# A change to a kernel

A Trainium2 kernel in raw Bass. Each change is traced through the code before it is run; then its result is given, and at the end why.

## The inputs

From the reference program:

~~~python
kernel_name = 'mk_conv_attn_hybrid_d4_conv_nchw128_r4_25f6aa'
~~~

The reference program's inputs, by name, type and shape:

~~~text
x: float32 [16, 32, 16, 16]
L0_conv_w_theta: float32 [4, 32]
L0_conv_w_phi: float32 [4, 32]
L0_conv_w_g: float32 [16, 32]
L0_conv_w_o: float32 [32, 16]
L0_conv_gamma: float32 [1]
L1_conv_gamma: float32 [32]
L1_conv_beta: float32 [32]
L1_conv_W_in: float32 [128, 32]
L1_conv_conv_w: float32 [64, 1, 4]
L1_conv_conv_b: float32 [64]
L1_conv_W_x: float32 [34, 64]
L1_conv_W_dt: float32 [64, 2]
L1_conv_b_dt: float32 [64]
L1_conv_A_log: float32 [64, 16]
L1_conv_D_skip: float32 [64]
L1_conv_W_out: float32 [32, 64]
L1_conv_W_p: float32 [32, 32]
L1_conv_b_p: float32 [32]
L1_conv_s1: float32 [1]
L1_conv_s2: float32 [1]
L2_attn_Wq: float32 [256, 32]
L2_attn_Wk: float32 [256, 32]
L2_attn_Wv: float32 [256, 32]
L2_attn_Wu: float32 [32, 256]
L2_attn_bu: float32 [32]
L2_ffn_router_w: float32 [32, 8]
L2_ffn_router_b: float32 [8]
L2_ffn_expert_w: float32 [8, 32, 32]
L2_ffn_expert_b: float32 [8, 32]
L3_attn_edge_index: int32 [2, 1048576]
L3_attn_edge_values: float32 [1048576]
L3_attn_positions: float32 [65536, 3]
L3_attn_qkv_w: float32 [32, 96]
L3_attn_qkv_b: float32 [96]
L3_attn_proj_w: float32 [32, 32]
L3_attn_proj_b: float32 [32]
L3_attn_gate_w: float32 [4, 1]
L3_attn_gate_b: float32 [4]
L3_ffn_ffn_w1: float32 [33, 19, 32, 128]
L3_ffn_ffn_b1: float32 [33, 19, 128]
L3_ffn_ffn_w2: float32 [33, 19, 128, 32]
L3_ffn_ffn_b2: float32 [33, 19, 32]
L3_ffn_wq: float32 [33, 19, 32, 32]
L3_ffn_wk: float32 [33, 19, 32, 32]
L3_ffn_wv: float32 [33, 19, 32, 32]
L3_ffn_wo: float32 [33, 19, 32, 32]
L3_ffn_attn_mask: bool [33, 19]
L3_ffn_ffn_mask: bool [33, 19]
~~~

## The kernel

This version passes the check below. Parts that the changes do not touch are left out, as marked.

~~~python
from contextlib import ExitStack
from itertools import islice
import concourse.bass as bass
from concourse import mybir
ALU = mybir.AluOpType
ACT = mybir.ActivationFunctionType
F32 = mybir.dt.float32
BF16 = mybir.dt.bfloat16
I32 = mybir.dt.int32
U32 = mybir.dt.uint32
U8 = mybir.dt.uint8
AX_X = mybir.AxisListType.X
AX_XY = mybir.AxisListType.XY
P = 128
C = 32
G = P // C
J = 4
N = 256
NT = J * N
HALF = 512
# ... lines 21 to 23 left out
def hybrid_kernel(nc, a, out):
    with ExitStack() as ctx:
        def sb(name, shape, dt=F32):
            return ctx.enter_context(nc.sbuf_tensor(name, shape, dt))
        def sem(name):
            return ctx.enter_context(nc.semaphore(name))
        ps = ctx.enter_context(nc.psum_tensor("ps", [P, 8, HALF], F32))
        def bank(k, n=1):
            return ps[:, k:k + n, :].rearrange("p a b -> p (a b)")
# ... lines 33 to 73 left out
        parts = late[0:BC, 0:J * HALF].bitcast(BF16)
# ... lines 75 to 77 left out
        work = sb("work", [P, 23 * NT])
        def area(at, n):
            return work[:, at * NT:(at + n) * NT]
# ... lines 81 to 104 left out
        x2 = sb("x2", [P, J, N + TAPS - 1])
        dA = sb("dA", [P, 2, NT])
        dBu = sb("dBu", [P, 2, NT])
        hst = sb("hst", [P, 2, NT])
        h_buf = [hst[:, 0, :], hst[:, 1, :], area(22, 1)]
        hC = sb("hC", [P, 2, NT])
        b_sb = sb("b_sb", [P, 2, NT])
        b_buf = [b_sb[:, 0, :], b_sb[:, 1, :], dA[:, 0, :], dA[:, 1, :]]
        b_rows = area(0, 1)
        b_dram = nc.dram_tensor("b_rows_all", [J, 2 * S, NT], F32, kind="Internal").ap()
        bn6 = sb("bn6", [P, J, 6])
        bn2 = sb("bn2", [P, J, 2])
        rs4 = sb("rs4", [P, J])
        H2 = 8
        WT = N // C
        wq2 = sb("wq2", [C, H2, C])
        wk2 = sb("wk2", [C, H2, C])
        wv2 = sb("wv2", [C, H2, C])
        wu_nat = sb("wu_nat", [C, H2 * C])
        wu_t = sb("wu_t", [C, H2 * C])
        w_km = sb("w_km", [P, H2, P])
        w_vu = sb("w_vu", [P, H2 * C])
        b_u = sb("b_u", [P, 1])
        band = sb("band", [P, 3, C])
        older, upto, after = band[:, 0, :], band[:, 1, :], band[:, 2, :]
# ... lines 130 to 144 stand in the diff
        rb_row = sb("rb_row", [1, G, E2])
        eb_bd = x2[0:G * E2, 0, 0:P]
        gate_t = area(13, 1)[0:G * E2, :]
        rank = sb("rank", [P, E2])
        TT = 2 * J
        lg = area(16, 1)[:, 0 * N:1 * N].rearrange("p (t e) -> p t e", e=E2)
        sel_a = area(16, 1)[:, 1 * N:2 * N].rearrange("p (t e) -> p t e", e=E2)
        sel_b = area(16, 1)[:, 2 * N:3 * N].rearrange("p (t e) -> p t e", e=E2)
        gate = area(16, 1)[:, 3 * N:4 * N].rearrange("p (t e) -> p t e", e=E2)
        top1 = sb("top1", [P, TT * G])
        top2 = sb("top2", [P, TT * G])
        mix = [area(14 + k, 1) for k in range(2)]
        EDGES = a["L3_attn_edge_values"].shape[0]
        EF = EDGES // P
        NCH = 4
        EC = EF // NCH
        SEG = 256
        SLOTS = 48
        CELLS = N * C
        CHUNK = 16
        GW = CHUNK
        SYMBOL = 6
        SPACE = SYMBOL + 1
        PLANES = 4
        flat2 = lambda t: t[:, :, :].rearrange("p a b -> p (a b)")
        e_row = [area(9 + 4 * k, 2).bitcast(I32) for k in range(3)] + [flat2(dA).bitcast(I32)]
        e_col = [area(11 + 4 * k, 2).bitcast(I32) for k in range(3)] + [flat2(dBu).bitcast(I32)]
# ... lines 172 to 174 left out
        k_a = hC[:, 1, SEG:2 * SEG].bitcast(I32)
        k_b = hC[:, 1, 2 * SEG:3 * SEG].bitcast(I32)
        k_key = hC[:, 1, 3 * SEG:4 * SEG].bitcast(I32)
        seg_bits = b_sb[:, 1, 0:SEG].bitcast(I32)
        top48 = b_sb[:, 1, SEG:SEG + SLOTS]
        d_a = b_sb[:, 1, 320:320 + SLOTS].bitcast(I32)
        d_b = b_sb[:, 1, 384:384 + SLOTS].bitcast(I32)
        d_c = b_sb[:, 1, 448:448 + SLOTS].bitcast(I32)
        d_row = b_sb[:, 1, 512:512 + SLOTS].bitcast(I32)
        d_col = b_sb[:, 1, 576:576 + SLOTS].bitcast(I32)
# ... lines 185 to 189 left out
        weight = sb("weight", [P, 1], I32)
        p_base = sb("p_base", [P, 2], I32)
# ... lines 192 to 198 left out
        inv_i = hC[:, 1, 0:G * 2 * C].rearrange("p (g c) -> p g c", g=G).bitcast(I32)
        symbols = hC[:, 1, G * 2 * C:G * 2 * C * PLANES].rearrange("p (g k c) -> p g k c", g=G, c=2 * C)
        g_row = dBu[:, 0, 0:GW].bitcast(I32)
        g_col = dBu[:, 1, 0:GW].bitcast(I32)
        g_x = hC[:, 0, SLOTS * C // 2:SLOTS * C // 2 + GW].bitcast(I32)
        g_u = hC[:, 0, SLOTS * C // 2 + GW:SLOTS * C // 2 + 2 * GW]
        over = sb("over", [P, 2])
        over_i = sb("over_i", [1, 1], I32)
# ... lines 207 to 229 left out
        added = work[:, 0:BL * G * KN].rearrange("p (b g k) -> p b g k", g=G, k=KN)
        k3 = work[:, 6 * NT:6 * NT + J * BL * G * KN].rearrange("p (s g k) -> p s g k", g=G, k=KN)
# ... lines 232 to 234 left out
        s3 = [work[:, (14 + 2 * k) * NT:(14 + 2 * k) * NT + G * BL * KN] for k in range(2)]
# ... lines 236 to 250 left out
        p4 = area(8, 1)[:, 0:HALF]
        pt4 = area(9, 1)[:, 0:HALF]
        y4 = area(10, 1)
        w4 = area(11, 1)[:, 0:4 * C].rearrange("p (k c) -> p k c", c=C)
        w1_4 = area(11, 1)[:, HALF:HALF + F]
        w2_4 = area(11, 1)[:, HALF + F:HALF + F + C]
        b1_4 = area(11, 1)[:, HALF + F + C:HALF + F + C + 1]
        b2_4 = area(11, 1)[:, HALF + F + C + 8:HALF + F + C + 9]
# ... lines 259 to 278 left out
        ctrl = sb("ctrl", [1, 1], I32)
# ... lines 280 to 343 left out
        qm_sb = sem("qm_sb")
        s2_ps = sem("s2_ps")
        v2_ps = sem("v2_ps")
        s2_read = sem("s2_read")
        v2_sb = sem("v2_sb")
# ... lines 349 to 354 left out
        o2_ps = sem("o2_ps")
# ... lines 356 to 475 left out
                    a["L2_ffn_expert_w"].rearrange("e d c -> d e c")
                yield eb_bd[E2 * g:E2 * g + E2, C * g:C * g + C], a["L2_ffn_expert_b"]
        n_ex = 16 * len(list(load_experts()))
        def load_w3():
            col = lambda v: v.rearrange("(c o) -> c o", o=1)
            qkv, qkv_b = a["L3_attn_qkv_w"], a["L3_attn_qkv_b"]
            hd = C // H3
            for g in range(G):
                r = slice(C * g, C * g + C)
                yield w_q3[r, r], qkv[:, 0:C]
                yield w_k3[r, r], qkv[:, C:2 * C]
                yield w_p3[r, r], a["L3_attn_proj_w"]
                yield b_q3[r, :], col(qkv_b)[0:C, :]
                yield b_k3[r, :], col(qkv_b)[C:2 * C, :]
                yield b_p3[r, :], col(a["L3_attn_proj_b"])
                for h in range(H3):
                    c = slice(2 * C + hd * h, 2 * C + hd * h + hd)
                    yield w_v3[r, h, hd * h:hd * h + hd], qkv[:, c]
                h, c = g, slice(2 * C + hd * g, 2 * C + hd * g + hd)
                yield b_v3[C * h + hd * h:C * h + hd * h + hd, :], col(qkv_b)[c, :]
                yield gate_w3[r, :], broadcast_rows(a["L3_attn_gate_w"][h, :], C)
                yield gate_b3[r, :], broadcast_rows(a["L3_attn_gate_b"][h:h + 1], C)
        n_w3 = 16 * len(list(load_w3()))
        n_w2 = 16 * len(list(load_w2()))
# ... lines 500 to 506 stand in the diff
            return dst, src if copies == 1 else broadcast_rows(src, copies)
        def load_attention_step(at):
            for k, name in enumerate(("wq", "wk", "wv", "wo")):
                yield step_weight(w4[:, k, :], name, at)
        def step_vector(name, at, copies):
            src = a["L3_ffn_" + name].rearrange("b o x -> (b o) x")[bass.ds(at, 1), :].rearrange("o x -> x o")
            return src if copies == 1 else broadcast_rows(src, copies)
        N_STEP = 16 * 4
        def step_flags(eng, active):
            code = eng.snap(active, min_val=0, max_val=4 * STEPS + 3)
            return code, code & 1, (code >> 1) & 1
        ATTN_PE = 3 + 3 * B
        ATTN_ACT = 3 + B
        ATTN_DVE = 2 + 3 * B
        FFN_PE = G + 1
        FFN_ACT = 3
        FIND, AFTER = 5, 3
        LINKS = 2 + FIND + AFTER
        FFN_DVE = 2
        def hold(eng, s_, value):
            eng.wait_ge(s_, value)
            eng.sem_inc(loop_passed, 1)
        def chained(eng, chain):
            count = [0]
# ... lines 531 to 535 left out
        def weigh_planes(eng, k, q):
            r = slice(CHUNK * q, CHUNK * (q + 1))
            return eng.tensor_tensor(plane_hot[k],
                                     col_hot[:, r, :].unsqueeze(2).to_broadcast([P, CHUNK, PLANES, C]),
                                     weighed[:, r, :].unsqueeze(3).to_broadcast([P, CHUNK, PLANES, C]),
                                     ALU.mult)
        def half(h):
            return slice(h * HALF, (h + 1) * HALF)
# ... lines 544 to 632 left out
        def _(pool):
# ... lines 634 to 636 left out
            nc.gpsimd.memset(zero_bf[:, :], 0.0)
            nc.gpsimd.memset(idle_bf[:, :], 0.0).then_inc(filled, 1)
# ... lines 639 to 651 left out
            link(nc.gpsimd.iota(ops_at[:, :].bitcast(I32), pattern=[[1, NOPS]], base=0, channel_multiplier=0))
# ... lines 653 to 703 left out
            nc.gpsimd.tensor_copy(pick_state[:, :, :, :],
                                  diag[0:BC, :].rearrange("p (v n) -> p n v", v=2).unsqueeze(3)
                                  .to_broadcast([BC, S, 2, 64])).then_inc(w_rows_sb, 1)
            pool.wait_ge(w1_dve, 1)
            for v, w in ((0, w_in1), (1, w_in2)):
                last = nc.gpsimd.tensor_tensor(w_taps[:, v, :, :],
                                               w[:, 0:64].unsqueeze(1).to_broadcast([P, TAPS, 64]),
# ... lines 711 to 717 left out
            for h in range(G):
                r = slice(C * h, C * h + C)
                link(nc.gpsimd.affine_select(out=older[r, :], in_=older[r, :], compare_op=ALU.is_gt,
                                             fill=0.0, base=0, pattern=[[1, C]], channel_multiplier=-1))
                link(nc.gpsimd.affine_select(out=upto[r, :], in_=upto[r, :], compare_op=ALU.is_ge,
                                             fill=0.0, base=0, pattern=[[1, C]], channel_multiplier=-1))
                link(nc.gpsimd.affine_select(out=after[r, :], in_=after[r, :], compare_op=ALU.is_gt,
# ... lines 725 to 769 left out
                if i >= 1:
                    gather(i - 1)
            gather(J * S - 1)
            assert J * S == 2 * C
            pool.wait_ge(x_new, 2 * 2)
            nc.gpsimd.memset(xpad[:, :, 0:C], 0.0).then_inc(filled, 1)
            nc.gpsimd.memset(eb_bd, 0.0)
            nc.gpsimd.memset(e_bd, 0.0).then_inc(filled, 1)
            pool.wait_ge(over_sb, 1)
            more = pool.value_load(over_i[0:1, 0:1], min_val=0, max_val=P)
            with pool.If(more > 0):
                pool.wait_ge(gathered, 16 * 2 * C)
                with pool.Fori(0, EDGES // (P * GW)) as t:
                    for k, dst in ((0, g_row), (1, g_col)):
                        src = a["L3_attn_edge_index"][k, :].rearrange("(t p f) -> t p f", p=P, f=GW)
                        nc.gpsimd.dma_start(dst, src[bass.ds(t, 1), :, :].rearrange(
                            "o p f -> (o p) f")).then_inc(gen_in, 16)
                    pool.wait_ge(gen_done, t + 1)
                    pool.sem_inc(loop_passed, 1)
                pool.wait_ge(tab_dve, 2)
                for i in range(2 * C):
                    gather(i, gathered_again)
                pool.wait_ge(gathered_again, 16 * 2 * C)
            pairs = lambda s: s.rearrange("p (s k) -> p s k", k=C)
# ... lines 794 to 817 stand in the diff
            pool.wait_ge(hit_sb, 1)
            for k in range(2):
                nc.gpsimd.dma_start(bias_dram[k, :].rearrange("(s p c) -> p s c", s=2, c=C),
                                    hit[:, :, k, :]).then_inc(bias_out, 16)
            pool.wait_ge(bias_out, 32)
            for h in range(H3):
                for k, dst in ((0, wgt), (1, msk)):
                    nc.gpsimd.dma_start(dst[C * h:C * h + C, :, 0:C],
                                        bias_dram[k, :].rearrange("(b q c) -> q b c", b=BL, c=C)
                                        ).then_inc(bias_in, 16)
            pool.wait_ge(x_new, 2 * 3)
            link(nc.gpsimd.iota(code_base, pattern=[[-4 * NOPS, NB], [-4, NOPS]], base=4 * STEPS,
                                channel_multiplier=0, allow_small_or_imprecise_dtypes=True))
            nc.gpsimd.memset(k3, 0.0).then_inc(filled, 1)
        @block.scalar
        def _(act):
            def edge_floats(c):
                act.wait_ge(dma_e[c], 32)
                last = nc.scalar.activation(e_key[c], e_row[c], ACT.Copy, scale=-65536.0)
                if c > 0:
                    last = nc.scalar.activation(e_col[c].bitcast(F32), e_col[c], ACT.Copy)
                last.then_inc(row_sb, 1)
            act.wait_ge(filled, FILLED["nat"])
            for dst, src in load_w0(QUERY_KEY):
# ... lines 842 to 942 left out
                    act.wait_ge(scan_done, i - 1)
                if i == 0:
                    act.wait_ge(dt_sb, 1)
                elif n == 0:
                    act.wait_ge(dt_later, j)
                src = dt_act[:, j * NT:(j + 1) * NT].rearrange("p (b t) -> p b t", t=N)
                dst = dA_ps[i % 2].rearrange("p (b t) -> p b t", t=N)
                nc.scalar.activation(dst[:, :, 1:], src[:, :, 1:], ACT.Exp,
                                     scale=a_neg[:, n:n + 1]).then_inc(dA_sb, 1)
            norm_steps(2, eps5)
            act.wait_ge(w2_ps, 1)
            act.wait_ge(filled, FILLED["w2"])
            for g in range(G):
                r = slice(C * g, C * g + C)
                nc.scalar.activation(w_km[r, :, r], bank(6)[r, 0:H2 * C].rearrange("p (h c) -> p h c", c=C),
                                     ACT.Copy, scale=float(C) ** -0.5)
            nc.scalar.activation(w_vu[:, :], bank(7)[:, 0:H2 * C], ACT.Copy).then_inc(w2_sb, 1)
            norm_steps(3, eps5)
            def query_heads(h):
                act.wait_ge(qm_ps, h + 1)
                nc.scalar.activation(qm[:, :, h, :], bank(QM_BANK[h], 2).rearrange("p (t q) -> p t q", q=C),
                                     ACT.Copy).then_inc(qm_sb, 1)
            def window_keys(u):
                act.wait_ge(s2_ps, u + 1)
# ... lines 967 to 984 stand in the diff
            act.wait_ge(gate_ps, 1)
            nc.scalar.activation(gate_t, bank(0, 2)[0:G * E2, :], ACT.Copy).then_inc(gate_copied, 1)
            norm_steps(5, eps5)
            act.wait_ge(dma_w3, n_w3)
            link(nc.scalar.activation(b_qh[:, :], head_scale[:, :], ACT.Copy, scale=b_q3[:, :]))
            act.wait_ge(qkv3_ps, 1)
            for h in range(H3):
                last = nc.scalar.activation(q3[:, :, h, :], bank(4, 2).rearrange("p (s q) -> p s q", q=C),
                                            ACT.Identity, bias=b_qh[:, h:h + 1],
                                            scale=head_scale[:, h:h + 1])
            last.then_inc(q3_sb, 1)
            for jp in range(2):
                act.wait_ge(v3_ps, jp + 1)
                nc.scalar.activation(v3[jp].rearrange("p (g n) -> p g n", g=G),
                                     bank(4 * jp, 4).rearrange("p (g n) -> p g n", g=G),
                                     ACT.Identity, bias=b_v3[:, :]).then_inc(v3_sb, 1)
            for jp in range(2):
                for j in (2 * jp, 2 * jp + 1):
                    act.wait_ge(s3_shift, j + 1)
                    nc.scalar.activation(s3[j % 2], s3[j % 2], ACT.Exp).then_inc(s3_exp, 1)
                for j in (2 * jp, 2 * jp + 1):
                    act.wait_ge(o3_ps, j + 1)
                    nc.scalar.activation(o3[:, j * N:(j + 1) * N], bank(4 * (j % 2))[:, 0:N],
                                         ACT.Copy).then_inc(o3_sb, 1)
# ... lines 1009 to 1052 left out
        def _(dve):
# ... lines 1054 to 1092 left out
            seg = lambda t: t.rearrange("p (s m) -> p s m", m=64)
            per_seg = lambda t, h: t[:, 16 * h:16 * h + 16]
            wide = lambda t, h: per_seg(t, h).unsqueeze(2).to_broadcast([P, 16, 64])
            for h in range(2):
                dve.wait_ge(first_ps, FIRST_PS["logits"] + h)
                link(V.tensor_reduce(per_seg(mx0, h), seg(bank(4 + 2 * h, 2)), AX_X, ALU.max))
                V.tensor_tensor(seg(pixels(att, h)), seg(bank(4 + 2 * h, 2)), wide(mx0, h),
                                ALU.subtract).then_inc(shifted0, 1)
            for h in range(2):
                dve.wait_ge(first_sb, FIRST_SB["exp"] + h)
                link(V.tensor_reduce(per_seg(sm0, h), seg(pixels(att, h)), AX_X, ALU.add))
                link(V.reciprocal(per_seg(rs0, h), per_seg(sm0, h)))
                V.tensor_tensor(seg(pixels(att, h)), seg(pixels(att, h)), wide(rs0, h), ALU.mult).then_inc(prob0, 1)
# ... lines 1106 to 1154 left out
            link(V.tensor_tensor(k_b, k_b, cand_i.bitcast(I32), ALU.bitwise_or))
# ... lines 1156 to 1161 left out
            def slot_fields(slots, base, link):
                n = slice(0, slots)
                t = top48[:, n].bitcast(I32)
                link(V.tensor_scalar(d_a[:, n], t, 13, CELLS - 1, ALU.logical_shift_right, ALU.bitwise_and))
                link(V.tensor_scalar(d_b[:, n], t, 8191, None, ALU.bitwise_and))
                link(V.tensor_tensor(d_b[:, n], d_b[:, n], base.to_broadcast([P, slots]), ALU.bitwise_or))
# ... lines 1168 to 1180 left out
                return V.tensor_tensor(col_hot[:, n, :],
                                       rows_at[:, 0:C].unsqueeze(1).to_broadcast([P, slots, C]),
                                       d_col[:, n].unsqueeze(2).to_broadcast([P, slots, C]), ALU.is_equal)
# ... lines 1184 to 1193 left out
            def planes_to_table(dst, base, link):
# ... lines 1195 to 1197 left out
                link(V.tensor_scalar(inv_i, weights.bitcast(I32), 23, None, ALU.logical_shift_right))
                link(V.tensor_scalar(inv_i, inv_i, -1, 254, ALU.mult, ALU.add))
                link(V.tensor_scalar(inv_i, inv_i, 23, None, ALU.logical_shift_left))
                link(V.tensor_tensor(symbols, shares, inv_i.bitcast(F32).unsqueeze(2)
                                     .to_broadcast([P, G, k3_, 2 * C]), ALU.mult))
# ... lines 1203 to 1208 left out
                link(V.tensor_tensor(number, number, base.unsqueeze(2).to_broadcast([P, G, 2 * C]), ALU.add))
# ... lines 1210 to 1230 left out
            V.tensor_copy(over_i[:, :], bank(0)[0:1, HALF - 1:HALF]).then_inc(over_sb, 1)
# ... lines 1232 to 1291 left out
                                          ALU.logical_shift_left))
                    glink(V.tensor_copy(k_a[:, 0:GW], rows_at[:, 0:GW]))
                    glink(V.tensor_tensor(k_b[:, 0:GW], k_b[:, 0:GW], k_a[:, 0:GW], ALU.bitwise_or))
                    glink(V.tensor_scalar(k_a[:, 0:GW], g_u, float(N), -1.0, ALU.is_lt, ALU.mult))
                    glink(V.tensor_scalar(k_b[:, 0:GW], k_b[:, 0:GW], 1 << 30, None, ALU.bitwise_or))
                    glink(V.tensor_tensor(k_key[:, 0:GW], k_b[:, 0:GW], k_a[:, 0:GW], ALU.bitwise_and))
                    sort_slots(k_key[:, 0:GW].bitcast(F32), GW // 8, glink)
                    glink(slot_fields(GW, p_base[:, 1:2], glink))
                    hot_rows(0, 0)
                    weigh_planes(V, 0, 0).then_inc(gen_slots, 1)
                    dve.wait_ge(gen_ps, t + 1)
                    V.tensor_copy(planes, ps[:, 0:4, 0:N]).then_inc(gen_sb, 1)
                    dve.wait_ge(gen_t, t + 1)
                    glink(planes_to_table(tab_new[:, :], g_base[:, 1, :], glink))
                    glink(V.tensor_tensor(tab[:, :], tab[:, :], tab_new[:, :], ALU.max))
                    glink(V.tensor_scalar(g_base[:, 1, :], g_base[:, 1, :], float(P * GW), None, ALU.add))
                    dve.sem_inc(gen_done, 1)
                    assert inside[0] == GEN, inside[0]
                table_indices(flink).then_inc(tab_dve, 1)
            def norm(k):
                for h in range(2):
                    norm_half(k, h, xn).then_inc(normed, 1)
            dve.wait_ge(filled, FILLED["alone"])
            for h in range(2):
# ... lines 1316 to 1331 stand in the diff
                link(V.tensor_reduce(sm2[:, u % 2, :], s2_buf[u % 3].rearrange("p (s k) -> p s k", k=C),
                                     AX_X, ALU.add))
                V.reciprocal(sm2[:, u % 2, :], sm2[:, u % 2, :]).then_inc(s2_scale, 1)
            def window_probs(u):
                dve.wait_ge(s2_prob, u + 1)
# ... lines 1337 to 1359 stand in the diff
            flat3 = lambda t: t[:, :, :].rearrange("p b k -> p (b k)")
            def bias_and_gates():
                dve.wait_ge(bias_in, 16 * 2 * H3)
                dg = diag[:, :].unsqueeze(1).to_broadcast([P, BL, C])
                link(V.memset(wgt[:, :, C:KN], 1.0))
                link(V.memset(msk[:, :, C:KN], 1.0))
                link(V.tensor_tensor(gate3[:, :, :], wgt[:, :, 0:C], dg, ALU.mult))
                link(V.tensor_tensor(wgt[:, :, 0:C], wgt[:, :, 0:C], gate3[:, :, :], ALU.subtract))
                link(V.tensor_tensor(wgt[:, :, 0:C], wgt[:, :, 0:C], dg, ALU.add))
                link(V.tensor_tensor(msk[:, :, 0:C], msk[:, :, 0:C], dg, ALU.max))
                dve.wait_ge(dma_w3, n_w3)
                link(V.tensor_scalar(gate3[:, :, :], wgt[:, :, 0:C], gate_w3[:, :], gate_b3[:, :], ALU.mult,
                                     ALU.add))
                link(V.tensor_tensor(gate3[:, :, :], gate3[:, :, :], msk[:, :, 0:C], ALU.mult))
                link(V.tensor_tensor(node_gate[:, 0:1], gate_w3[:, :], gate_b3[:, :], ALU.add))
                link(V.tensor_scalar(node_gate[:, 0:1], node_gate[:, 0:1], 1.0 / C, None, ALU.mult))
                link(V.tensor_scalar(gate3[:, :, :], gate3[:, :, :], node_gate[:, 0:1], None, ALU.add))
                link(V.tensor_scalar(flat3(msk), flat3(msk), -1.0, 1e30, ALU.add, ALU.mult))
                spread_g = lambda t: t[:, :, :].unsqueeze(2).to_broadcast([P, BL, G, KN])
                link(V.tensor_tensor(added, spread_g(msk), spread_g(wgt), ALU.add))
            norm(4)
            wide8 = lambda t: t[:, :].unsqueeze(2).to_broadcast([P, TT * G, E2])
            ranks = rank[:, :].unsqueeze(1).to_broadcast([P, TT * G, E2])
            dve.wait_ge(lg_ps, 1)
# ... lines 1384 to 1403 left out
            for t in range(TT):
# ... lines 1405 to 1409 left out
                w = gate[:, G * t:G * t + G, :].unsqueeze(3)
                V.tensor_tensor(mix[t % 2].rearrange("p (e g c) -> p g e c", e=E2, g=G),
                                bank(4 + 2 * (t % 2), 2).rearrange("p (g e c) -> p g e c", g=G, c=C),
                                w.to_broadcast([P, G, E2, C]), ALU.mult).then_inc(ex_sb, 1)
# ... lines 1414 to 1430 left out
            def block_scores(j):
# ... lines 1432 to 1439 left out
                V.tensor_tensor(keys, keys, mx3[:, k, :].unsqueeze(2).to_broadcast([P, G * BL, KN]),
                                ALU.subtract).then_inc(s3_shift, 1)
            def block_probs(j):
# ... lines 1443 to 1450 left out
                link(V.tensor_tensor(a_, keys[:, :, 0:C], mx3[:, k, :].unsqueeze(2)
                                     .to_broadcast([P, G * BL, C]), ALU.add))
                link(V.tensor_tensor(a_, a_, sm3[:, k, :].unsqueeze(2).to_broadcast([P, G * BL, C]), ALU.mult))
                four = a3[k].rearrange("p (b g k) -> p b g k", g=G, k=C)
                link(V.tensor_tensor(four, four, gate3[:, :, :].unsqueeze(2).to_broadcast([P, BL, G, C]),
# ... lines 1456 to 1475 left out
            def find_step(link):
                link(V.max(best8[:, :], h_t[0:1, 0:NOPS]))
                link(V.max_index(best8_i[:, :], best8[:, :], h_t[0:1, 0:NOPS]))
                link(V.tensor_tensor(one_hot[:, :], ops_at[:, :], best8_i[:, 0:1].to_broadcast([1, NOPS]),
                                     ALU.is_equal))
                link(V.tensor_tensor(picked, codes_left, one_hot[:, :].unsqueeze(1)
                                     .to_broadcast([1, NB, NOPS]), ALU.mult))
                link(V.max(code8[:, :], picked.rearrange("p b o -> p (b o)")))
                return V.tensor_copy(ctrl[:, :], code8[:, 0:1])
            def drop_blocks(link):
                link(V.tensor_scalar(later[:, :], code_top[:, :], code8[:, 0:1], None, ALU.is_lt))
                link(V.tensor_tensor(codes_left, codes, later[:, :].unsqueeze(2).to_broadcast([1, NB, NOPS]),
# ... lines 1488 to 1504 left out
            with dve.Fori(0, ROUNDS) as outer:
                with dve.If_ne(active, 0):
                    with dve.Fori(0, ROUNDS) as inner:
                        i = outer * ROUNDS + inner
                        with dve.If_ne(active, 0):
                            code, attends, feeds = step_flags(dve, active)
                            ATTN_LINKS = 3 * B + 1
                            with dve.If(attends > 0):
# ... lines 1513 to 1516 left out
                                for b in range(B):
# ... lines 1518 to 1523 left out
                                    V.tensor_tensor(p4.rearrange("p (h k) -> p h k", h=2),
                                                    p4.rearrange("p (h k) -> p h k", h=2),
                                                    mx4.unsqueeze(2).to_broadcast([P, 2, N]),
# ... lines 1527 to 1566 left out
        def _(pe):
            T = nc.tensor
            def keep_warm(count, k):
                for _ in range(count):
                    T.matmul(bank(k), zero_bf[:, :], idle_bf[:, :], start=True, stop=True, skip_group_check=True)
            def both_halves(k, weight, src):
                for h in range(2):
                    last = T.matmul(bank(k + h), weight, src[:, h * HALF:(h + 1) * HALF],
# ... lines 1575 to 1577 left out
            keep_warm(12, 7)
# ... lines 1579 to 1582 left out
            keep_warm(4, 5)
# ... lines 1584 to 1603 left out
            keep_warm(12, 3)
# ... lines 1605 to 1626 left out
            keep_warm(10, 7)
# ... lines 1628 to 1642 left out
            def input_taps(q):
                part, jp = q // 2, q % 2
                for k in range(TAPS if part == 0 else 1):
                    for v, src, w in ((0, x1, w_in1), (1, x2, w_in2)):
                        for g in range(G):
                            r = slice(C * g, C * g + C)
                            first = k if part == 0 else TAPS - 1
                            last = T.matmul(bank(4 * (1 - jp) + g)[64 * v:64 * v + 64, :],
                                            w_taps[r, v, k, :] if part == 0 else w[r, 64:128],
                                            src[r, 2 * jp:2 * jp + 2, first:first + N], start=(k == 0),
                                            stop=(part == 1 or k == TAPS - 1), skip_group_check=True)
# ... lines 1654 to 1663 left out
            def clear_planes():
                for g in range(G):
                    r = slice(C * g, C * g + C)
                    last = T.matmul(bank(g)[:, 0:2 * P], zero_bf[r, :],
                                    zero_bf[r, :].unsqueeze(1).to_broadcast([C, 2, P]), start=True,
                                    stop=False, skip_group_check=True)
                return last
            def put_chunk(k, ends):
                for s_ in range(CHUNK):
                    for g in range(G):
                        r = slice(C * g, C * g + C)
                        last = T.matmul(bank(g)[:, 0:N], plane_hot[k][r, s_, :, :].rearrange("p k c -> p (k c)"),
                                        row_hot[k][r, s_, :], start=False, stop=(ends and s_ == CHUNK - 1),
                                        skip_group_check=True)
# ... lines 1678 to 1690 left out
            def state_rows(k, at):
                for h in range(2):
                    for j in range(J):
                        last = T.matmul(bank(at + h)[2 * S * j:2 * S * (j + 1), :],
                                        w_rows[:, k, :, :].rearrange("p v n -> p (v n)"),
                                        u_act[:, j * NT + h * HALF:j * NT + (h + 1) * HALF], start=True,
                                        stop=(k == 0), skip_group_check=True)
                return last
            def part_left(r):
                pe.wait_ge(part_round, r)
                for h in range(2):
                    last = T.matmul(bank(6 + h), minus[:, :], c_part[r - 1][:, half(h)], start=False,
                                    stop=r == PARTS - 1, skip_group_check=True)
# ... lines 1704 to 1713 left out
            T.matmul(bank(0)[0:1, HALF - 1:HALF], over[:, 0:1], one_col[:, :], start=True, stop=True,
                     skip_group_check=True)
# ... lines 1716 to 1724 left out
            def spread_c(i):
# ... lines 1726 to 1729 left out
                for h in range(2):
                    last = T.matmul(bank(2 + h), pick_state[:, n, :, :].rearrange("p v i -> p (v i)"),
                                    parts[:, j * NT + h * HALF:j * NT + (h + 1) * HALF],
                                    start=True, stop=True)
                last.then_inc(c_ps, 1)
            def add_state(i):
                j, n = i // S, i % S
                if n == 0:
                    if j > 0:
                        pe.wait_ge(gated, j)
                    for h in range(2):
                        T.matmul(bank(6 + h), skip_diag[:, :],
                                 u_act[:, j * NT + h * HALF:j * NT + (h + 1) * HALF], start=True, stop=False)
                pe.wait_ge(hc_done, i + 1)
                for h in range(2):
                    last = T.matmul(bank(6 + h), ident[:, :], hC[:, i % 2, h * HALF:(h + 1) * HALF],
# ... lines 1746 to 1754 left out
            for h in range(2):
                for w, src in ((skip_1, x1), (skip_2, x2)):
                    T.matmul(bank(h), w, src[:, 2 * h:2 * h + 2, TAPS - 1:], start=(src is x1), stop=False,
                             skip_group_check=True)
            add_state(J * S - 1)
            pe.wait_ge(gated, J)
            for b in range(B):
                j, g = b // G, b % G
                last = T.matmul(bank(j // 2)[C * g:C * g + C, N * (j % 2):N * (j % 2) + N], wout_t[:, :],
                                z_act[:, b * N:(b + 1) * N], start=False, stop=True, skip_group_check=True)
# ... lines 1765 to 1769 left out
            for h in range(H2):
# ... lines 1771 to 1779 left out
            def stream_norm(k, news, free):
# ... lines 1781 to 1783 left out
                keep_warm(1, free)
                for h in range(2):
                    pe.wait_ge(squared, 2 * k - 1 + h)
                    one_half(2, averager[:, :], sq, h).then_inc(variance, 1)
                keep_warm(6, free)
            pe.wait_ge(over_sb, 1)
            more = pe.value_load(over_i[0:1, 0:1], min_val=0, max_val=P)
            with pe.If(more > 0):
                pe.wait_ge(w2_sb, 1)
                with pe.Fori(0, EDGES // (P * GW)) as t:
                    pe.wait_ge(gen_slots, t + 1)
                    pe.sem_inc(loop_passed, 1)
                    clear_planes()
                    put_chunk(0, True).then_inc(gen_ps, 1)
                    pe.wait_ge(gen_sb, t + 1)
                    turn_planes().then_inc(gen_t, 1)
                pe.wait_ge(gen_done, EDGES // (P * GW))
            pe.wait_ge(filled, FILLED["mask"])
            stream_norm(3, 2, 4)
            pe.wait_ge(normed, 2 * 2)
            pe.wait_ge(w2_sb, 1)
            def project(h):
                k = QM_BANK[h]
                for i in range(2):
# ... lines 1808 to 1879 stand in the diff
            rb = rb_row[:, :, :].rearrange("p g e -> p (g e)")
            pe.wait_ge(dma_ex, n_ex)
            ebd = e_bd[:, :, :].rearrange("p g e -> p (g e)")
            for t in range(TT):
                o = bank(4)[:, t * G * E2:(t + 1) * G * E2]
                T.matmul(o, one_row[:, :], rb, start=True, stop=False)
                last = T.matmul(o, xn[:, t * P:t * P + P], r_bd[:, :, :].rearrange("p g e -> p (g e)"),
                                start=False, stop=True)
            last.then_inc(lg_ps, 1)
            def combine(t):
                o = bank(2 + t // 4)[:, P * (t % 4):P * (t % 4) + P]
                T.matmul(o, eb_bd, gate_t[:, t * P:t * P + P], start=True, stop=False)
                pe.wait_ge(ex_sb, t + 1)
                for e in range(E2):
                    last = T.matmul(o, mix[t % 2][:, P * e:P * e + P], ident[:, :], start=False,
                                    stop=(e == E2 - 1))
                last.then_inc(y2_part, 1)
            for t in range(TT):
                if t == 0:
                    pe.wait_ge(lg_shifted, 1)
                if t >= 2:
                    pe.wait_ge(ex_sb, t - 1)
                for k in range(2):
                    o = bank(4 + 2 * (t % 2) + k)
                    last = T.matmul(o, xn[:, t * P:t * P + P], ebd[:, k * HALF:(k + 1) * HALF], start=True,
# ... lines 1905 to 1921 left out
            for jp in range(2):
# ... lines 1923 to 1925 left out
                for g in range(G):
                    last = T.matmul(bank(4 * jp + g), w_v3[C * g:C * g + C, :, :].rearrange("p h c -> p (h c)"),
                                    xn[C * g:C * g + C, jp * HALF:(jp + 1) * HALF], start=True, stop=True)
# ... lines 1929 to 1964 left out
            def per_batch(k, weight, src):
                for g in range(G):
                    r = slice(C * g, C * g + C)
                    for h in range(2):
                        last = T.matmul(bank(k + h)[r, :], weight[r, :], src[r, h * HALF:(h + 1) * HALF],
# ... lines 1970 to 1975 left out
            with pe.Fori(0, ROUNDS) as outer:
                with pe.If_ne(active, 0):
                    with pe.Fori(0, ROUNDS) as inner:
                        i = outer * ROUNDS + inner
                        with pe.If_ne(active, 0):
# ... lines 1981 to 2020 left out
                            with pe.If(feeds > 0):
                                keep_warm(4, 7)
# ... lines 2023 to 2025 left out
                                for g in range(G):
                                    r = slice(C * g, C * g + C)
                                    for h in range(2):
                                        last = T.matmul(bank(2 * g + h), w1_4[r, :], h4[r, h * HALF:(h + 1) * HALF],
# ... lines 2030 to 2032 left out
                                for g in (0, 2, 1, 3):
# ... lines 2034 to 2037 left out
                                    for h in range(2):
                                        last = T.matmul(bank(h)[C * g:C * g + C, :], w2_4,
                                                        hid[:, g * NT + h * HALF:g * NT + (h + 1) * HALF],
                                                        start=True, stop=True)
                                last.then_inc(ffn_pe, 1)
                                keep_warm(8, 7)
# ... lines 2044 to 2076 left out
~~~

## The check

Each version is built for the chip and then run in the instruction-level simulator with its race detector on. The run must end, and the outputs must be finite and agree with the reference within bounds. A version can fail by a data race, a semaphore race, a deadlock, NaN or inf, wrong values, a read of memory that it has not written, or a refusal by the build. The simulator fills memory that was never written with NaN and refuses most reads of bytes that still belong to an earlier tile.

## Change 1, to the kernel above

~~~diff
--- before.py
+++ after.py
@@ -130,15 +130,16 @@
         idle_bf = sb("idle_bf", [P, HALF], BF16)
         zero_bf = sb("zero_bf", [P, P], BF16)
         qm = area(0, 8).rearrange("p (t h q) -> p t h q", h=H2, q=C)
-        s2_buf = [work[:, 8 * NT + k * HALF:8 * NT + (k + 1) * HALF] for k in range(3)]
-        pt_buf = [work[:, 8 * NT + (3 + k) * HALF:8 * NT + (4 + k) * HALF] for k in range(2)]
-        lu_buf = [work[:, 11 * NT + k * NT:11 * NT + (k + 1) * NT].rearrange("p (g m w q) -> p g m w q", g=2, m=WT, w=2)
-                  for k in range(2)]
-        vm_buf = [work[:, 13 * NT + k * HALF:13 * NT + (k + 1) * HALF] for k in range(4)]
+        s2_buf = [area(8 + k, 1) for k in range(3)]
+        pt_buf = [area(11 + k, 1) for k in range(2)]
+        lu_buf = [area(13 + 2 * k, 2).rearrange("p (g m w q) -> p g m w q", g=G, m=WT, w=2) for k in range(2)]
+        vm_buf = [area(19 + k, 1) for k in range(4)]
         PAD = C + N
         xpad = work[:, 17 * NT:17 * NT + J * PAD].rearrange("p (j t) -> p j t", t=PAD)
-        mx2 = sb("mx2", [P, 2, 16])
-        sm2 = sb("sm2", [P, 2, 16])
+        UNITS = 2 * J
+        SEGS = G * WT
+        mx2 = sb("mx2", [P, 2, SEGS])
+        sm2 = sb("sm2", [P, 2, SEGS])
         E2 = 8
         r_bd = sb("r_bd", [P, G, E2])
         e_bd = x1[:, :, :].rearrange("p j t -> p (j t)")[:, 0:NT].rearrange("p (g e) -> p g e", g=G)
@@ -500,7 +501,7 @@
         n_w0 = 16 * len(list(load_w0(QUERY_KEY + VALUE)))
         n_wo = 16 * len(list(load_wo()))
         n_w1 = 16 * len(list(load_w1()))
-        QM_BANK = (0, 2, 4, 0) + (4,) * 4
+        QM_BANK = (0, 2, 4, 6) + (6,) * 4
         def step_weight(dst, name, at, copies=G):
             src = a["L3_ffn_" + name].rearrange("b o x y -> (b o) x y")[bass.ds(at, 1), :, :] \
                 .rearrange("o x y -> (o x) y")
@@ -794,24 +795,24 @@
             def window_weights(u):
                 pool.wait_ge(s2_scale, u + 1)
                 nc.gpsimd.tensor_tensor(pairs(s2_buf[u % 3]), pairs(s2_buf[u % 3]),
-                                        sm2[:, u % 2, :].unsqueeze(2).to_broadcast([P, 16, C]),
+                                        sm2[:, u % 2, :].unsqueeze(2).to_broadcast([P, SEGS, C]),
                                         ALU.mult).then_inc(s2_prob, 1)
             def window_bands(u):
-                src = pt_buf[u % 2].rearrange("p (g m q) -> p g m q", g=2, m=WT)
+                src = pt_buf[u % 2].rearrange("p (g m q) -> p g m q", g=G, m=WT)
                 dst = lu_buf[u % 2]
                 pool.wait_ge(p2_t, u + 1)
                 if u >= 2:
                     pool.wait_ge(o2_ps, u - 1)
                 nc.gpsimd.tensor_tensor(dst[:, :, :, 0, :], src,
-                                        upto.unsqueeze(1).unsqueeze(1).to_broadcast([P, 2, WT, C]), ALU.mult)
+                                        upto.unsqueeze(1).unsqueeze(1).to_broadcast([P, G, WT, C]), ALU.mult)
                 nc.gpsimd.tensor_tensor(dst[:, :, 0:WT - 1, 1, :], src[:, :, 1:, :],
-                                        after.unsqueeze(1).unsqueeze(1).to_broadcast([P, 2, WT - 1, C]),
+                                        after.unsqueeze(1).unsqueeze(1).to_broadcast([P, G, WT - 1, C]),
                                         ALU.mult).then_inc(p2_sb, 1)
-            for u in range(16):
+            for u in range(UNITS):
                 window_weights(u)
                 if u >= 1:
                     window_bands(u - 1)
-            window_bands(15)
+            window_bands(UNITS - 1)
             pool.wait_ge(gathered, 16 * 2 * C)
             nc.gpsimd.tensor_tensor(hit[:, :, 0, :], hit[:, :, 0, :], hit[:, :, 1, :],
                                     ALU.mult).then_inc(hit_sb, 1)
@@ -967,18 +968,20 @@
                 if u >= 3:
                     act.wait_ge(p2_t, u - 2)
                 nc.scalar.activation(s2_buf[u % 3].rearrange("p (s k) -> p s k", k=C),
-                                     bank(2 * (u % 2), 2).rearrange("p (s w k) -> p s w k", w=2, k=C)[:, :, 1, :],
+                                     bank(0, 4).rearrange("p (s w k) -> p s w k", w=2, k=C)[:, :, 1, :],
                                      ACT.Copy).then_inc(s2_copied, 1)
             for h in range(4):
                 query_heads(h)
             window_keys(0)
-            for u in range(16):
-                if u < 15:
-                    window_keys(u + 1)
+            for u in range(UNITS):
+                if u < 2:
+                    query_heads(4 + 2 * u)
                 act.wait_ge(s2_shifted, u + 1)
                 nc.scalar.activation(s2_buf[u % 3], s2_buf[u % 3], ACT.Exp).then_inc(s2_exp, 1)
-                if u < 4:
-                    query_heads(4 + u)
+                if u < UNITS - 1:
+                    window_keys(u + 1)
+                if u < 2:
+                    query_heads(5 + 2 * u)
             norm_steps(4, eps5)
             act.wait_ge(lg_shifted, 1)
             nc.scalar.activation(gate[:, :, :], gate[:, :, :], ACT.Exp).then_inc(lg_exp, 1)
@@ -1316,16 +1319,17 @@
                 dve.wait_ge(rstd_sb, 2 * 3 - 1 + h)
                 V.tensor_tensor(xpad[:, 2 * h:2 * h + 2, C:], bank(h).rearrange("p (j t) -> p j t", t=N),
                                 rstd[:, half(h)].rearrange("p (j t) -> p j t", t=N), ALU.mult).then_inc(normed, 1)
-            def window_scores(u):
-                s = s2_buf[u % 3]
-                seg = s.rearrange("p (s k) -> p s k", k=C)
+            def window_merge(u):
+                seg = s2_buf[u % 3].rearrange("p (s k) -> p s k", k=C)
                 dve.wait_ge(s2_copied, u + 1)
-                V.copy_predicated(seg, older.bitcast(I32).unsqueeze(1).to_broadcast([P, 16, C]),
-                                  bank(2 * (u % 2), 2).rearrange("p (s w k) -> p s w k", w=2, k=C)[:, :, 0, :]
+                V.copy_predicated(seg, older.bitcast(I32).unsqueeze(1).to_broadcast([P, SEGS, C]),
+                                  bank(0, 4).rearrange("p (s w k) -> p s w k", w=2, k=C)[:, :, 0, :]
                                   ).then_inc(s2_read, 1)
+            def window_shift(u):
+                seg = s2_buf[u % 3].rearrange("p (s k) -> p s k", k=C)
                 dve.wait_ge(s2_read, u + 1)
                 link(V.tensor_reduce(mx2[:, u % 2, :], seg, AX_X, ALU.max))
-                V.tensor_tensor(seg, seg, mx2[:, u % 2, :].unsqueeze(2).to_broadcast([P, 16, C]),
+                V.tensor_tensor(seg, seg, mx2[:, u % 2, :].unsqueeze(2).to_broadcast([P, SEGS, C]),
                                 ALU.subtract).then_inc(s2_shifted, 1)
             def window_sums(u):
                 dve.wait_ge(s2_exp, u + 1)
@@ -1337,23 +1341,26 @@
                 if u >= 2:
                     dve.wait_ge(p2_sb, u - 1)
                 V.transpose(pt_buf[u % 2], s2_buf[u % 3]).then_inc(p2_t, 1)
-            def window_values(u):
-                dve.wait_ge(v2_ps, u + 1)
-                if u >= 4:
+            def window_values(u, pair):
+                dve.wait_ge(v2_ps, 2 * u + pair + 1)
+                if u >= 4 and pair == 0:
                     dve.wait_ge(o2_ps, u - 3)
-                for g in range(2):
-                    last = V.transpose(vm_buf[u % 4][:, g * N:(g + 1) * N], bank(4 + g)[:, 0:N])
+                for d in range(2):
+                    g = 2 * pair + d
+                    last = V.transpose(vm_buf[u % 4][:, g * N:(g + 1) * N], bank(4 + d)[:, 0:N])
                 last.then_inc(v2_sb, 1)
-            for u in range(18):
-                if u < 16:
-                    window_scores(u)
-                if 1 <= u < 17:
+            for u in range(UNITS + 2):
+                if u < UNITS:
+                    window_merge(u)
+                    window_values(u, 0)
+                    window_shift(u)
+                if 1 <= u <= UNITS:
                     window_sums(u - 1)
                 if u >= 2:
                     window_probs(u - 2)
-                if u < 16:
-                    window_values(u)
-            dve.wait_ge(o2_ps, 16)
+                if u < UNITS:
+                    window_values(u, 1)
+            dve.wait_ge(o2_ps, UNITS)
             for h in range(2):
                 V.scalar_tensor_tensor(X[:, half(h)], bank(6 + h), b_u[:, :], X[:, half(h)], ALU.add,
                                        ALU.add).then_inc(x_new, 1)
@@ -1808,72 +1815,72 @@
                     last = T.matmul(bank(k + i), w_km[:, h, :], xpad[:, 2 * i:2 * i + 2, C:],
                                     start=True, stop=True)
                 last.then_inc(qm_ps, 1)
-            for h in range(3):
+            for h in range(4):
                 project(h)
-            pe.wait_ge(qm_sb, 1)
-            project(3)
-            for k in range(2):
-                T.matmul(bank(6 + k), zero_bf[:, :], idle_bf[:, :], start=True, stop=False,
-                         skip_group_check=True)
+            def clear_outputs():
+                pe.wait_ge(qm_sb, H2)
+                for k in range(2):
+                    T.matmul(bank(6 + k), zero_bf[:, :], idle_bf[:, :], start=True, stop=False,
+                             skip_group_check=True)
             def unit(u):
-                return u // 8, u // 2 % 4, u % 2
+                return u // J, u % J
             def unit_scores(u):
-                hg, j, gp = unit(u)
-                if u < 2:
+                hg, j = unit(u)
+                if u == 0:
                     pe.wait_ge(qm_sb, 4)
                 else:
-                    pe.wait_ge(s2_read, u - 1)
-                if u == 8:
-                    pe.wait_ge(qm_sb, H2)
-                for d in range(2):
-                    keep_warm(2, 2 * (u % 2) + d)
+                    pe.wait_ge(s2_read, u)
+                for g in range(G):
+                    keep_warm(1, g)
                 for m in range(WT):
-                    for d in range(2):
-                        g = 2 * gp + d
+                    for g in range(G):
                         r = slice(C * g, C * g + C)
-                        last = T.matmul(bank(2 * (u % 2) + d)[:, 2 * C * m:2 * C * m + 2 * C],
+                        last = T.matmul(bank(g)[:, 2 * C * m:2 * C * m + 2 * C],
                                         qm[r, j * WT + m, 4 * hg:4 * hg + 4, :].rearrange("p h q -> p (h q)"),
                                         xpad[r, j, m * C:m * C + 2 * C], start=True, stop=True)
                 last.then_inc(s2_ps, 1)
-            def unit_values(u):
-                hg, j, gp = unit(u)
-                if u >= 1:
-                    pe.wait_ge(v2_sb, u)
-                if u <= 4:
-                    pe.wait_ge(qm_sb, 3 if u == 0 else 4 + u)
+            def unit_values(u, pair):
+                hg, j = unit(u)
+                if u + pair > 0:
+                    pe.wait_ge(v2_sb, 2 * u + pair)
                 for d in range(2):
-                    g = 2 * gp + d
+                    g = 2 * pair + d
                     r = slice(C * g, C * g + C)
                     last = T.matmul(bank(4 + d)[:, 0:N], w_vu[r, 4 * hg * C:4 * (hg + 1) * C],
                                     xpad[r, j, C:], start=True, stop=True)
                 last.then_inc(v2_ps, 1)
             def unit_output(u):
-                hg, j, gp = unit(u)
+                hg, j = unit(u)
                 pe.wait_ge(p2_sb, u + 1)
-                pe.wait_ge(v2_sb, u + 1)
+                pe.wait_ge(v2_sb, 2 * u + 2)
                 for m in range(WT):
                     w = 2 if m < WT - 1 else 1
-                    for d in range(2):
-                        g = 2 * gp + d
+                    for g in range(G):
                         q0 = j % 2 * N + m * C
                         last = T.matmul(bank(6 + j // 2)[C * g:C * g + C, q0:q0 + w * C],
-                                        vm_buf[u % 4][:, d * N + m * C:d * N + m * C + C],
-                                        lu_buf[u % 2][:, d, m, 0:w, :].rearrange("p w q -> p (w q)"), start=False,
-                                        stop=(u == 15 and m == WT - 1), skip_group_check=True)
+                                        vm_buf[u % 4][:, g * N + m * C:g * N + m * C + C],
+                                        lu_buf[u % 2][:, g, m, 0:w, :].rearrange("p w q -> p (w q)"), start=False,
+                                        stop=(u == UNITS - 1 and m == WT - 1), skip_group_check=True)
                 last.then_inc(o2_ps, 1)
             unit_scores(0)
-            unit_values(0)
-            for u in range(16):
-                if u < 15:
+            unit_values(0, 0)
+            for u in range(UNITS):
+                if u < 2:
+                    pe.wait_ge(qm_sb, 4 + 2 * u)
+                    project(4 + 2 * u)
+                unit_values(u, 1)
+                if u < UNITS - 1:
                     unit_scores(u + 1)
-                if u < 4:
-                    pe.wait_ge(v2_sb, u + 1)
-                    project(4 + u)
-                if u < 15:
-                    unit_values(u + 1)
+                if u < 2:
+                    pe.wait_ge(qm_sb, 5 + 2 * u)
+                    project(5 + 2 * u)
+                if u == 2:
+                    clear_outputs()
                 if u >= 3:
                     unit_output(u - 3)
-            for u in range(13, 16):
+                if u < UNITS - 1:
+                    unit_values(u + 1, 0)
+            for u in range(UNITS - 3, UNITS):
                 unit_output(u)
             stream_norm(4, 3, 4)
             pe.wait_ge(normed, 2 * 3)
~~~

### Trace

1. Hunks in order.
 - Buffers: `s2_buf` becomes areas 8–10, `pt_buf` 11–12, `lu_buf` 13–14 and 15–16, `vm_buf` 19–22. `mx2` and `sm2` grow to `[P, 2, SEGS]`. New names are `UNITS` and `SEGS`.
 - `QM_BANK` becomes (0,2,4,6) and then 6 four times.
 - Pool: the window functions take G groups and run 8 units.
 - Scalar: `window_keys` reads `bank(0, 4)`, and the last four `query_heads` calls are interleaved differently.
 - Vector: `window_scores` splits into merge and shift, and `window_values` takes a pair.
 - Tensor: `project`, `clear_outputs` and the unit functions are reordered; semaphores qm_sb, qm_ps, s2_*, v2_*, p2_*, o2_ps.

2. Shapes. G = 4, WT = 8, SEGS = 32, UNITS = 8. One `s2_buf` has 1024 columns, or 32 segments of 32. `bank(0, 4)` has 2048 columns, (s w k) = 32·2·32, and column g·512 + m·64 + w·32 + k gives s = 8g + m. The pool view "(g m q)" is 4·8·32 = 1024. `lu_buf` is 4·8·2·32 = 2048, which is two areas. `vm_buf` holds 4·256 = 1024. All agree. The cell `lu[.., 7, 1, :]` is never written; the output uses `w = 1` at m = 7, so it is never read.

3. Overlap inside `work`. `qm` fills 0–8 NT. `xpad` has 4·288 = 1152 columns, 17 to 18.125 NT. `lu_buf[1]` ends at 17 NT and `vm_buf[0]` begins at 19 NT. No window buffers overlap. Areas 15, 16 and 19–22 are newly used. Could an old tenant still be alive? `h_buf[2]` is area 22, a scan buffer; `e_col[2]` is areas 19–20, edge data. The scan feeds the earlier layer's X, which the norm in front of this phase consumes. `mix` and `lg` in areas 14–16 are written only after the next norm. Some declarations are left out, so other tenants of 19–22 cannot be excluded; nothing printed is live there. `mx2` and `sm2` add 128 bytes each per partition.

4. Projections. `project(0..3)` write banks 0–1, 2–3, 4–5 and 6–7. Are 6 and 7 free for `project(3)`? Their last printed readers are the `w_km` and `w_vu` activations, which end with `w2_sb`; the tensor queue waits `w2_sb >= 1` before projecting. Banks 0–1 were read for `xpad`, and `normed >= 4` precedes. Banks 2–3 held the variance, whose reader feeds rstd before normed. Closed.

5. First unit on the tensor queue. `unit_scores(0)` waits `qm_sb >= 4`, so banks 0–7 have been read out. `unit_values(0, 0)` needs no wait of its own, because bank 4's reader `query_heads(2)` is covered by that 4. At u = 0: `qm_sb >= 4`, `project(4)` in bank 6, then `unit_values(0, 1)` after `v2_sb >= 1`, `unit_scores(1)` after `s2_read >= 1`, `qm_sb >= 5`, `project(5)`, and `unit_values(1, 0)` after `v2_sb >= 2`.

6. Does scalar order meet this without a cycle? After `window_keys(0)`, scalar does `query_heads(4)` (qm_ps 5, already issued), exp(0) after s2_shifted 1, `window_keys(1)` (s2_ps 2, issued before the qm_sb 5 wait), then `query_heads(5)` (qm_ps 6). Vector runs merge(0), values(0,0) with v2_ps 1, shift(0), then values(0,1) with v2_ps 2. The tensor queue gives v2_ps 2 after v2_sb 1, which values(0,0) supplies. No cycle.

7. u = 1. Tensor: qm_sb 6, `project(6)`, values(1,1) at v2_sb 3, scores(2) at s2_read 2, qm_sb 7, `project(7)`, values(2,0) at v2_sb 4. Scalar: query 6, exp(1), keys(2), query 7. Vector: merge(1), values(1,0) with v2_ps 3, shift(1), sums(0), values(1,1) with v2_ps 4. Query 6 needs only qm_ps 7, issued after qm_sb 6, which query 5 gave. The waits descend.

8. u = 2 and 3. `clear_outputs` waits `qm_sb >= 8`; query 7 follows keys(2), so it arrives. The clearing matmuls with `start=True` cover both banks before `unit_output(0)` at u = 3, so the left-over `project(7)` data does not enter the sums. Does scores(4) see heads 4–7 without its own wait? The qm_sb 8 wait at u = 2 comes earlier on the same queue. The Trainium skill's rule that a later group without `first_mm` adds where bits are set fits: the clear overwrites with zeros and the outputs add.

9. Middle trip u = 4. keys(4) on scalar, issued at its u = 3, waits p2_t 2, and probs(1) ran on vector at u = 3. Vector values(4,0) waits v2_ps 9 and o2_ps 1. Tensor issues `unit_output(0)` at u = 3 before values(4,0): it needs p2_sb 1 and v2_sb 2. Pool bands(0) follows weights(1), which needs s2_scale 2 from sums(1) at vector u = 2. Available.

10. Reuse distances. `s2_buf[u%3]`: rewritten after p2_t u−2, so probs(u−3) has read it. `pt_buf`: probs(u) waits p2_sb u−1, bands(u−2). `lu_buf`: bands(u) waits o2_ps u−1, output(u−2). `vm_buf`: the wait o2_ps u−3 stands at pair 0 and covers pair 1 in queue order. `sm2[u%2]`: does sums(u) overwrite what pool's weights(u−2) still reads? probs(u−2), one trip earlier on vector, waited s2_prob u−1. Closed.

11. Bank conflicts. Scalar copies banks 0–3, vector merges after s2_copied, and tensor rewrites after `s2_read >= u`. The Trainium skill warns that even two readers of one bank collide; scalar and vector are ordered here by s2_copied. Vector transposes banks 4–5 while scalar reads 0–3 or 6–7: different banks. Tensor rewrites 4–5 only after v2_sb 2u + pair. Row tiles go to distinct banks, g to `bank(g)` and d to `bank(4 + d)`, with v2_sb between pairs.

12. End. Tensor at u = 7 does values(7,1) at v2_sb 15, output(4), then outputs 5–7, the last at p2_sb 8 and v2_sb 16. Vector trips 8 and 9 do sums(7), probs(6) and probs(7). Pool's `window_bands(7)` follows. Vector waits o2_ps 8, then reads banks 6–7. `stream_norm(4, 3, 4)` warms bank 4 after v2_sb 16. All totals match: 8 for s2, p2 and o2, 16 for v2, 8 for qm.

13. Operands: pool touches only SBUF, with partition plus three free dims; scalar and vector read PSUM across banks as fp32, one PSUM input each. No printed line breaks a rule.

14. The riskiest new access is `project(3)` and its successors in banks 6–7, which now share space with the output accumulators. It is closed by `pe.wait_ge(qm_sb, H2)` in `clear_outputs`, issued before the first output. The remaining doubt is an unseen tenant of areas 15–16 and 19–22. The forecast is that the version passes.

Verdict before the run: it passes the check (chance of passing: 82 in 100).

### Result

The version passed the check. It also gave the right result on a Trainium2 chip.

## Why change 1 passed

A near version deadlocked:

~~~text
DeadlockException: Deadlock detected!
simulate(): machine quiescent with 58 timeline(s) still parked — deadlock:
  core 0 I-1334: parked on SemWait { wait: SyncWait { sync_type: semaphore, id: 174, ant_name: Some("s2_scale"), wait_mode: sem_ge_imm, wait_value: Some(2), wait_reg: None }, receive_overhead_ns: 35 }
  core 0 I-1716: parked on SemWait { wait: SyncWait { sync_type: semaphore, id: 172, ant_name: Some("s2_shifted"), wait_mode: sem_ge_imm, wait_value: Some(3), wait_reg: None }, receive_overhead_ns: 8 }
[cut]
~~~

From that version to this one (the hunks that bear on the fault; 2 others are left out):

~~~diff
--- before.py
+++ after.py
@@ -134,5 +134,5 @@
         pt_buf = [area(11 + k, 1) for k in range(2)]
         lu_buf = [area(13 + 2 * k, 2).rearrange("p (g m w q) -> p g m w q", g=G, m=WT, w=2) for k in range(2)]
-        vm_buf = [area(19 + k, 1) for k in range(2)]
+        vm_buf = [area(19 + k, 1) for k in range(4)]
         PAD = C + N
         xpad = work[:, 17 * NT:17 * NT + J * PAD].rearrange("p (j t) -> p j t", t=PAD)
@@ -1344,9 +1344,9 @@
             def window_values(u, pair):
                 dve.wait_ge(v2_ps, 2 * u + pair + 1)
-                if u >= 2 and pair == 0:
-                    dve.wait_ge(o2_ps, u - 1)
+                if u >= 4 and pair == 0:
+                    dve.wait_ge(o2_ps, u - 3)
                 for d in range(2):
                     g = 2 * pair + d
-                    last = V.transpose(vm_buf[u % 2][:, g * N:(g + 1) * N], bank(4 + d)[:, 0:N])
+                    last = V.transpose(vm_buf[u % 4][:, g * N:(g + 1) * N], bank(4 + d)[:, 0:N])
                 last.then_inc(v2_sb, 1)
             for u in range(UNITS + 2):
@@ -1859,5 +1859,5 @@
                         q0 = j % 2 * N + m * C
                         last = T.matmul(bank(6 + j // 2)[C * g:C * g + C, q0:q0 + w * C],
-                                        vm_buf[u % 2][:, g * N + m * C:g * N + m * C + C],
+                                        vm_buf[u % 4][:, g * N + m * C:g * N + m * C + C],
                                         lu_buf[u % 2][:, g, m, 0:w, :].rearrange("p w q -> p (w q)"), start=False,
                                         stop=(u == UNITS - 1 and m == WT - 1), skip_group_check=True)
~~~

The easiest place to break was the queue order on Vector. Trip u runs `window_values(u, 0)` before `window_shift(u)`, `window_sums(u - 1)` and `window_probs(u - 2)`. A wait there on output progress therefore holds back work that the outputs need.

The near version had two `vm_buf` slots and `if u >= 2 and pair == 0: dve.wait_ge(o2_ps, u - 1)`. At u = 2 Vector waits for `o2_ps` 1, which is `unit_output(0)`. That needs `p2_sb` 1 from `window_bands(0)`, which Pool runs after `window_weights(1)`. `window_weights(1)` needs `s2_scale` 2 from `window_sums(1)`, queued behind the blocked wait on Vector.

The message fits: a wait on `s2_scale` 2 and one on `s2_shifted` 3, because `window_shift(2)` is also behind it. The Vector wait on `o2_ps` is likely in the part cut.

Four slots and `dve.wait_ge(o2_ps, u - 3)` from u = 4 keep it right. `window_values(4, 0)` needs `unit_output(0)`, which needs `window_sums(1)` and `window_probs(0)`, both done in Vector trip 2. The rule, in-order queues with waits that must lead back to earlier work, comes from the code; the Trainium skill gives Vector and Pool strict FIFO queues.

The trace in hindsight. The forecast was right. Step 9 decided it: `values(4,0)` waits `o2_ps` 1, and `sums(1)` at Vector u = 2 supplies the chain, which is the cycle the near version closes. Step 10 named the matching `vm_buf` wait. Step 14 ranked banks 6–7 riskiest, though the near run broke elsewhere. Step 3 rested on left-out declarations, and step 4 partly on printed readers only; the passing runs speak against another live tenant of areas 15–16 and 19–22 on the paths that ran.

To carry over. When a software pipeline gets a buffer-reuse wait, follow it round the queues: the output awaited must depend only on work that the waiting engine issues before that wait, and the number of slots sets how far back it may reach.
